# A change to a kernel

A Trainium2 kernel in raw Bass. Each change is traced through the code before it is run; then its result is given, and at the end why.

## The kernel

This version passes the check below. Parts that the changes do not touch are left out, as marked.

~~~python
import math
from contextlib import ExitStack
import concourse.bass as bass
from concourse import mybir
P = 128
ALU = mybir.AluOpType
ACT = mybir.ActivationFunctionType
F32 = mybir.dt.float32
F32R = mybir.dt.float32r
I32 = mybir.dt.int32
AX_X = mybir.AxisListType.X
HEAD_DIM = 32
HEADS_PER_GROUP = P // HEAD_DIM
TOK = 512
SUB = TOK // P
EPS = 1e-5
MASK_BIAS = -10000.0
class Memory:
# ... lines 19 to 24 left out
    def sbuf(self, name, shape, dtype=F32):
        return self.stack.enter_context(self.nc.sbuf_tensor(f"{self.phase}_{name}", shape, dtype))
    def psum(self, name, shape):
        return self.stack.enter_context(self.nc.psum_tensor(f"{self.phase}_{name}", shape, F32))
    def sem(self, name):
        self.sems.append(self.nc.alloc_semaphore(f"{self.phase}_{name}"))
        return self.sems[-1]
# ... lines 32 to 44 left out
def token_phase(nc, name, x_in, ln_w, ln_b, attn=None, proj_w=None, x_out=None, v_w=None, v_out=None,
                qk=(), xn_out=None):
    dim = x_in.shape[1]
    tiles = x_in.shape[0] // TOK
# ... lines 49 to 59 left out
    with ExitStack() as stack:
# ... lines 61 to 66 left out
        identity = m.sbuf("identity", [P, P])
# ... lines 68 to 85 left out
        turned = m.psum("turned", [P, 4, TOK])
# ... lines 87 to 114 left out
        with nc.Block() as block:
# ... lines 116 to 286 left out
            def _(dve):
                def norm(t, u):
                    dve.wait_ge(x_loaded[u], 16 * (t // 2 + 1))
                    for s in range(SUB):
                        if proj_w is not None:
                            dve.wait_ge(proj_done, SUB * t + s + 1)
                            nc.vector.tensor_tensor(x[:, u, s], turned[:, s], x[:, u, s], ALU.add).then_inc(x_ready, 1)
# ... lines 294 to 301 left out
                    def var_of(a, b):
                        dve.wait_ge(moments_done, SUB * t + b)
                        nc.vector.tensor_scalar(var[:, a:b], moments[:, a:b, 1], EPS, None, ALU.add).then_inc(var_done, 1)
                    half = SUB // 2
                    for s in range(half):
                        stats_of(s)
                    dve.wait_ge(stats_done, SUB * t + half)
# ... lines 309 to 318 left out
                    for s in range(SUB):
                        nc.vector.tensor_scalar(xn[:, u, s], x[:, u, s], moments[:, s, 0:1], rstd[:, s:s + 1],
                                                ALU.subtract, ALU.mult).then_inc(xn_ready, 1)
# ... lines 322 to 326 left out
                def low_parts(t, items):
                    for n in items:
                        if n < n_v:
                            dve.wait_ge(result_done, t * n_out + n + 1)
                            dve.wait_ge(v_stored[n], 16 * t)
                            nc.vector.tensor_copy(v_sb[:, n], result[:, n % 4]).then_inc(result_read, 1)
# ... lines 333 to 346 left out
                    nc.vector.tensor_tensor(w_low[:, k], w_raw[:, k % 2], w_high[:, k].bitcast(F32),
                                            ALU.subtract).then_inc(w_ready, 1)
                    if k == 0:
                        norm(0, 0)
                low_turned(0, 0)
                body(0, 0, True)
                body(1, 1, True)
                with dve.Fori(1, tiles // 2 - 1) as pair:
                    body(2 * pair, 0, True)
# ... lines 356 to 422 stand in the diff
        first_read = m.sem("first_read")
        row_max_done = m.sem("row_max_done")
        turned = m.sem("turned")
        max_high_done = m.sem("max_high_done")
        second_done = m.sem("second_done")
        exp_done = m.sem("exp_done")
        pair_done = m.sem("pair_done")
        weighted_done = m.sem("weighted_done")
        total_done = m.sem("total_done")
        inverse_done = m.sem("inverse_done")
# ... lines 433 to 439 stand in the diff
                return
            if alone and not isinstance(value, int):
# ... lines 442 to 449 stand in the diff
                def stacked(dst, src, parts, rows, cols, sem):
                    for j, part in enumerate(parts):
                        sp.dma_start(dst[j * HEAD_DIM:(j + 1) * HEAD_DIM].bitcast(F32),
# ... lines 453 to 487 stand in the diff
                def load_max(i):
                    ge(sp, first_read, n_reads * (i + 1), alone=True)
# ... lines 490 to 667 stand in the diff
                    exponentials(i)
            @block.vector
            def _(dve):
                for par in range(2):
# ... lines 672 to 696 stand in the diff
                        ge(dve, turned, i)
# ... lines 698 to 733 stand in the diff
    chunks = dim // P
    pieces = next(n for n in range(-(-keys // P), keys) if keys % n == 0)
    piece = keys // pieces
    assert keys <= TOK
    with ExitStack() as stack:
        m = Memory(nc, stack, "context")
        raw = m.sbuf("raw", [P, 2, chunks, dim])
        w_high = m.sbuf("w_high", [P, 2, chunks, dim], F32R)
        w_low = m.sbuf("w_low", [P, 2, chunks, dim], F32R)
        c_raw = m.sbuf("c_raw", [P, chunks, keys])
        c_high = m.sbuf("c_high", [P, chunks, keys], F32R)
        c_low = m.sbuf("c_low", [P, chunks, keys], F32R)
        k_high = m.sbuf("k_high", [P, chunks, keys], F32R)
        k_low = m.sbuf("k_low", [P, chunks, keys], F32R)
        v_sb = m.sbuf("v_sb", [P, pieces, dim])
        mask_raw = m.sbuf("mask_raw", [batches, batch_keys], I32)
        bias = m.sbuf("bias", [batches, batch_keys])
        bias_high = m.sbuf("bias_high", [batches, batch_keys], F32R)
        bias_low = m.sbuf("bias_low", [batches, batch_keys], F32R)
        result = m.psum("result", [P, 4 + pieces, TOK])
# ... lines 754 to 763 left out
        with nc.Block() as block:
            @block.sync
            def _(sp):
# ... lines 767 to 771 left out
                for part, src in ((0, bias_high), (1, bias_low)):
                    sp.dma_start(mask_rows[:, part], src[:].bitcast(F32)).then_inc(stored, 16)
                for g in range(chunks):
                    sp.wait_ge(result_ready, g + 1)
                    for part, src in ((0, k_high), (1, k_low)):
                        sp.dma_start(k_t[part, g * P:(g + 1) * P, :], src[:, g].bitcast(F32)).then_inc(stored, 16)
                for n in range(pieces):
                    sp.wait_ge(result_ready, chunks + n + 1)
                    sp.dma_start(v[n * piece:(n + 1) * piece, :], v_sb[0:piece, n]).then_inc(stored, 16)
                sp.wait_ge(stored, 16 * (2 + 2 * chunks + pieces))
            @block.scalar
            def _(act):
# ... lines 784 to 788 left out
                for g in range(chunks):
                    act.wait_ge(product_done, g + 1)
                    nc.scalar.activation(k_high[:, g], result[:, g, 0:keys], ACT.Copy).then_inc(k_high_done, 1)
            @block.vector
            def _(dve):
# ... lines 794 to 800 left out
                nc.vector.tensor_scalar(bias[:], mask_raw[:], -1.0, 1.0, ALU.mult, ALU.add).then_inc(bias_done, 1)
                dve.wait_ge(bias_done, 1)
                nc.vector.tensor_scalar(bias[:], bias[:], MASK_BIAS * math.sqrt(HEAD_DIM), None,
                                        ALU.mult).then_inc(bias_done, 1)
# ... lines 805 to 816 left out
            def _(pe):
                pe.wait_ge(split_done, 2)
                for g in range(chunks):
                    for c in range(chunks):
                        cols = slice(g * P, (g + 1) * P)
                        mm = product(nc, result[:, g, 0:keys], (w_high[:, 0, c, cols], w_low[:, 0, c, cols]),
# ... lines 823 to 825 left out
                for n in range(pieces):
                    for c in range(chunks):
                        cols = slice(n * piece, (n + 1) * piece)
# ... lines 829 to 831 left out
def mlp_phase(nc, x_in, xn, w1, b1, w2, b2, out):
    dim, hidden = w1.shape
    tiles = x_in.shape[0] // TOK
    chunks = dim // P
    steps = hidden // P
    lag = 2
    per_set = 4
    sets = steps // per_set
    ring = 4
    slots = 2
    with ExitStack() as stack:
# ... lines 843 to 881 left out
        with nc.Block() as block:
# ... lines 883 to 917 left out
            def _(pe):
                def first_product(t, u, j):
# ... lines 920 to 926 left out
                    for c in range(chunks):
                        mm = product(nc, hidden_sum[:, j % ring],
# ... lines 929 to 931 left out
                def second_product(t, j):
# ... lines 933 to 935 left out
                    for s in range(SUB):
                        if j == 0 and not (isinstance(t, int) and t == 0):
                            pe.wait_ge(out_done, SUB * (t - 1) + s + 1)
                        cols = slice(s * P, (s + 1) * P)
                        mm = product(nc, out_sum[:, s], (h_high[:, j % slots, cols], h_low[:, j % slots, cols]),
# ... lines 941 to 954 left out
            def _(act):
                def gelu(t, j):
                    act.wait_ge(hidden_done, steps * t + j + 1)
                    if not (isinstance(t, int) and t == 0 and j < 2):
                        act.wait_ge(h_ready, steps * t + j - 1)
# ... lines 960 to 973 left out
            def _(dve):
                def split_h(t, j):
                    dve.wait_ge(gelu_done, steps * t + j + 1)
                    if not (isinstance(t, int) and t == 0 and j < slots):
                        dve.wait_ge(h_used, steps * t + j - slots + 1)
                    nc.vector.tensor_copy(h_high[:, j % slots], h[:, j % 2]).then_inc(h_high_done, 1)
                    dve.wait_ge(h_high_done, steps * t + j + 1)
                    nc.vector.tensor_tensor(h_low[:, j % slots], h[:, j % 2], h_high[:, j % slots].bitcast(F32),
                                            ALU.subtract).then_inc(h_ready, 1)
                def add_bias(t, u):
                    dve.wait_ge(x_loaded[u], 16 * (t // 2 + 1))
                    for s in range(SUB):
                        nc.vector.tensor_tensor(x[:, u, s], x[:, u, s], b2_row[:], ALU.add).then_inc(bias_added, 1)
                def finish(t, u):
                    dve.wait_ge(h_used, steps * (t + 1))
                    dve.wait_ge(bias_added, SUB * (t + 1))
                    for s in range(SUB):
                        nc.vector.tensor_tensor(x[:, u, s], out_sum[:, s], x[:, u, s], ALU.add).then_inc(out_done, 1)
# ... lines 992 to 1005 left out
                finish(tiles - 1, 1)
def transformer_block(nc, x, ctx_t, mask, ln0_w, ln0_b, wq, wk, wv, sa_w, ln1_w, ln1_b, cq_w, ck_w, cv_w, ca_w,
                      ln2_w, ln2_b, fc1_w, fc1_b, fc2_w, fc2_b, out):
    tokens, dim = x.shape
    batches, batch_keys = mask.shape
    def scratch(name, shape):
        return nc.dram_tensor(name, shape, F32, kind="Internal").ap()
    q_t = scratch("q_t", [2, dim, tokens])
    k_t = scratch("k_t", [2, dim, tokens])
    v = scratch("v", [tokens, dim])
    self_t = scratch("self_t", [2, dim, tokens])
    x1 = scratch("x1", [tokens, dim])
    cq_t = scratch("cq_t", [2, dim, tokens])
    ck_t = scratch("ck_t", [2, dim, batches * batch_keys])
    cv = scratch("cv", [batches * batch_keys, dim])
    mask_rows = scratch("mask_rows", [batches, 2, batch_keys])
    cross_t = scratch("cross_t", [2, dim, tokens])
# ... lines 1023 to 1032 stand in the diff
    import numpy as np
    import concourse.bacc as bacc
    from concourse.bass_utils import run_bass_kernel_spmd
    def arr(name):
        return np.asarray(inputs[name])
    def turned(a):
        return np.ascontiguousarray(a.T)
    def columns(a):
        return np.ascontiguousarray(a.reshape(-1, P).T)
    x = arr("x")
    batches, length, dim = x.shape
    w = {k: arr(f"L0_xattn_{k}") for k in ("ln0_w", "ln0_b", "qkv_w", "sa_proj_w", "ln1_w", "ln1_b", "q_w", "k_w", "v_w",
                                           "ca_proj_w", "ln2_w", "ln2_b", "fc1_w", "fc1_b", "fc2_w", "fc2_b")}
    arrays = {
        "x": np.ascontiguousarray(x.reshape(batches * length, dim)),
        "ctx_t": turned(arr("ctx_1024").reshape(-1, dim)),
        "mask": np.ascontiguousarray(arr("mask_BxS2_ik0")),
        "ln0_w": columns(w["ln0_w"]), "ln0_b": columns(w["ln0_b"]),
        "wq": turned(w["qkv_w"][0:dim]), "wk": turned(w["qkv_w"][dim:2 * dim]), "wv": turned(w["qkv_w"][2 * dim:]),
        "sa_w": turned(w["sa_proj_w"]),
        "ln1_w": columns(w["ln1_w"]), "ln1_b": columns(w["ln1_b"]),
        "cq_w": turned(w["q_w"]), "ck_w": turned(w["k_w"]), "cv_w": turned(w["v_w"]), "ca_w": turned(w["ca_proj_w"]),
# ... lines 1055 to 1065 left out
~~~

## The check

Each version is built for the chip and then run in the instruction-level simulator with its race detector on. The run must end, and the outputs must be finite and agree with the reference within bounds. A version can fail by a data race, a semaphore race, a deadlock, NaN or inf, wrong values, a read of memory that it has not written, or a refusal by the build. The simulator fills memory that was never written with NaN and refuses most reads of bytes that still belong to an earlier tile.

## Change 1, to the kernel above

~~~diff
--- before.py
+++ after.py
@@ -356,67 +356,103 @@
                     body(2 * pair + 1, 1, True)
                 body(tiles - 2, 0, True)
                 body(tiles - 1, 1, False)
-def attention_phase(nc, name, q_t, k_t, v, out, keys, mask_rows=None):
+def attention_phase(nc, name, q_t, k_t, v, out, keys, tiles_per_stage, mask_rows=None):
     tokens = q_t.shape[2]
     batches = k_t.shape[2] // keys
     features = q_t.shape[1]
     groups_per_batch = features // P
-    tiles_per_batch = tokens // batches // TOK
+    r_tiles = tiles_per_stage
+    span = r_tiles * TOK
+    stages_per_group = tokens // batches // span
     groups = batches * groups_per_batch
-    stages = groups * tiles_per_batch
+    stages = groups * stages_per_group
     heads = HEADS_PER_GROUP
     scale = 1.0 / math.sqrt(HEAD_DIM)
     masked = mask_rows is not None
     base = 3 * HEAD_DIM
     score_rows = base + (2 if masked else 0)
     exp_rows = score_rows + 2
+    long = keys >= TOK
     n_k = -(-keys // P)
     width = keys // n_k
-    assert width * n_k == keys
+    assert width * n_k == keys and n_k % 2 == 0
+    steps = r_tiles * n_k
     sets = [list(range(k, min(k + 4, n_k))) for k in range(0, n_k, 4)]
-    long = keys >= TOK
+    head_sets = [[a] for a in range(heads)] if long else [list(range(heads))]
+    item_banks = 2 if long else 1
     if long:
-        items = [(a, s, k0) for a in range(heads) for s in range(SUB) for k0 in range(0, keys, TOK)]
+        items = [(a, s, k0) for a in range(heads) for s in range(r_tiles * SUB) for k0 in range(0, keys, 2 * TOK)]
     else:
-        items = [(a, s, 0) for a in range(heads) for s in range(0, SUB, 2)]
+        items = [(a, s, 0) for a in range(heads) for s in range(0, r_tiles * SUB, 2)]
     n_items = len(items)
     per_head = n_items // heads
     n_reads = n_items + 1
-    items_per_key_tile = -(-n_items // max(1, n_k - 3)) if long else n_items // n_k
-    p_slots = 4 if long else n_k
-    pairs = n_k // 2 if long else 0
-    n_sums = pairs or n_k
-    v_lag = 2 if long else 1
-    sum_lag = 4 if long else 1
+    n_max = heads * r_tiles * SUB
+    p_slots = 4
+    pairs = n_k // 2
+    n_pairs = r_tiles * pairs
+    n_acc = 2 if r_tiles > 1 else 1
+    v_lag = 2
+    sum_lag = 4
+    due = [[] for _ in range(2 * steps)]
+    for t in range(steps):
+        due[t + v_lag].append(("weigh", t))
+    for p in range(n_pairs):
+        r, k = p // pairs, p % pairs
+        at = r * n_k + 2 * k + sum_lag
+        if n_acc == 1:
+            at = min(at, (r + 1) * n_k + v_lag - 1)
+        due[at].append(("add_up", p))
+    schedule = []
+    n_parts = 2 * n_items
+    done = 0
+    for t in range(steps):
+        jobs = [(what, n, -1) for what, n in due[t + steps]] + [(what, n, 0) for what, n in due[t]]
+        quota = -(-n_parts * (t + 1) // max(steps - 3, 1))
+        for a in range(heads):
+            schedule.append(("second", t * heads + a, 0))
+            upto = min(n_parts, done + -(-(quota - done) * 1 // (heads - a)))
+            schedule += [("first", n, 1) for n in range(done, upto)]
+            done = upto
+            if jobs and a % 2 == 1:
+                take = len(jobs) if a == heads - 1 else -(-len(jobs) // 2)
+                schedule += jobs[:take]
+                jobs = jobs[take:]
+            if done == n_parts and ("turn", 0, 1) not in schedule:
+                schedule.append(("turn", 0, 1))
+    tail = [(what, n, 0) for t in range(steps, 2 * steps) for what, n in due[t]]
+    def ends_tile(what, n):
+        return what == "add_up" and n % pairs == pairs - 1
+    late_tiles = [n // pairs for what, n, _ in tail if ends_tile(what, n)]
     with ExitStack() as stack:
         m = Memory(nc, stack, name)
         k_move = m.sbuf("k_move", [P, heads, keys], F32R)
         k_hold = m.sbuf("k_hold", [P, heads, keys], F32R)
-        q_hold = m.sbuf("q_hold", [P, heads, TOK], F32R)
-        q_move = m.sbuf("q_move", [P, 2, heads, TOK], F32R)
+        q_hold = m.sbuf("q_hold", [P, heads, span], F32R)
+        q_move = m.sbuf("q_move", [P, 2, heads, span], F32R)
         v_sb = m.sbuf("v_sb", [P, n_k, P])
         expo = m.sbuf("expo", [P, p_slots, heads, TOK])
-        pair_sum = m.sbuf("pair_sum", [P, 2, heads, TOK]) if pairs else None
+        pair_sum = m.sbuf("pair_sum", [P, 2, heads, TOK])
         ones = m.sbuf("ones", [P, HEAD_DIM])
         identity = m.sbuf("identity", [P, P])
-        part_max = m.sbuf("part_max", [P, heads * SUB, keys // TOK]) if long else None
-        row_max = m.sbuf("row_max", [P, heads * SUB])
-        max_high = m.sbuf("max_high", [heads * SUB, P], F32R)
-        max_low = m.sbuf("max_low", [heads * SUB, P], F32R)
+        part_max = m.sbuf("part_max", [P, n_max, keys // (2 * TOK)]) if long else None
+        row_max = m.sbuf("row_max", [P, n_max])
+        max_high = m.sbuf("max_high", [n_max, P], F32R)
+        max_low = m.sbuf("max_low", [n_max, P], F32R)
         inverse = m.sbuf("inverse", [P, TOK])
         mean = m.sbuf("mean", [P, TOK])
-        mean_high = m.sbuf("mean_high", [P, TOK], F32R)
-        mean_low = m.sbuf("mean_low", [P, TOK], F32R)
-        first = m.psum("first", [P, 2, TOK])
-        second = m.psum("second", [P, 4, TOK])
-        weighted = m.psum("weighted", [P, TOK])
-        total = m.psum("total", [P, TOK])
+        mean_high = m.sbuf("mean_high", [P, 2, TOK], F32R)
+        mean_low = m.sbuf("mean_low", [P, 2, TOK], F32R)
+        first = m.psum("first", [P, 2, item_banks * TOK])
+        second = m.psum("second", [P, 2, TOK])
+        weighted = m.psum("weighted", [P, n_acc, TOK])
+        total = m.psum("total", [P, n_acc, TOK])
         ident_done = m.sem("ident_done")
         constant_rows = m.sem("constant_rows")
-        k_move_loaded = [m.sem(f"k_move_loaded{a}") for a in range(heads)]
+        k_move_loaded = [m.sem(f"k_move_loaded{h}") for h in range(len(head_sets))]
         k_hold_loaded = [m.sem(f"k_hold_loaded{j}") for j in range(len(sets))]
         v_loaded = [m.sem(f"v_loaded{j}") for j in range(len(sets))]
-        q_hold_loaded = [m.sem(f"q_hold_loaded{a}") for a in range(heads)]
+        q_hold_loaded = [m.sem(f"q_hold_loaded{h}") for h in range(len(head_sets))]
         q_move_loaded = m.sem("q_move_loaded")
         max_loaded = m.sem("max_loaded")
         first_done = m.sem("first_done")
@@ -433,7 +469,7 @@
         mean_done = m.sem("mean_done")
         mean_high_done = m.sem("mean_high_done")
         mean_ready = m.sem("mean_ready")
-        out_stored = m.sem("out_stored")
+        out_stored = [m.sem(f"out_stored{u}") for u in range(2)]
         waits_passed = m.sem("waits_passed")
         def ge(eng, sem, value, alone=False):
             if isinstance(value, int) and value <= 0:
@@ -442,8 +478,7 @@
                 wait_alone(eng, sem, value, waits_passed)
             else:
                 eng.wait_ge(sem, value)
-        k_move_count = 16 * (3 + masked)
-        k_hold_count = 16 * (3 + masked)
+        k_count = 16 * (3 + masked)
         with nc.Block() as block:
             @block.sync
             def _(sp):
@@ -453,35 +488,38 @@
                                      src[part, rows, cols].rearrange("(a d) t -> d a t", d=HEAD_DIM)).then_inc(sem, 16)
                 def group_of(g):
                     return g // groups_per_batch, g % groups_per_batch
-                def load_k_move(g, a):
+                def mask_of(b, n_heads, k0, n):
+                    return mask_rows[b, :, k0:k0 + n].unsqueeze(1).to_broadcast([2, n_heads, n])
+                def load_k_move(g, h):
                     b, group = group_of(g)
-                    stacked(k_move[:, a:a + 1], k_t, (0, 0, 1), bass.ds(group * P + a * HEAD_DIM, HEAD_DIM),
-                            bass.ds(b * keys, keys), k_move_loaded[a])
+                    a, n = head_sets[h][0], len(head_sets[h])
+                    stacked(k_move[:, a:a + n], k_t, (0, 0, 1), bass.ds(group * P + a * HEAD_DIM, n * HEAD_DIM),
+                            bass.ds(b * keys, keys), k_move_loaded[h])
                     if masked:
-                        sp.dma_start(k_move[base:base + 2, a].bitcast(F32), mask_rows[b]).then_inc(k_move_loaded[a], 16)
+                        sp.dma_start(k_move[base:base + 2, a:a + n].bitcast(F32), mask_of(b, n, 0, keys)).then_inc(
+                            k_move_loaded[h], 16)
                 def load_k_hold(g, j):
                     b, group = group_of(g)
                     k0, n = sets[j][0] * width, len(sets[j]) * width
                     stacked(k_hold[:, :, k0:k0 + n], k_t, (0, 0, 1), bass.ds(group * P, P),
                             bass.ds(b * keys + k0, n), k_hold_loaded[j])
                     if masked:
-                        sp.dma_start(k_hold[base:base + 2, :, k0:k0 + n].bitcast(F32),
-                                     mask_rows[b, :, k0:k0 + n].unsqueeze(1).to_broadcast([2, heads, n])
-                                     ).then_inc(k_hold_loaded[j], 16)
+                        sp.dma_start(k_hold[base:base + 2, :, k0:k0 + n].bitcast(F32), mask_of(b, heads, k0, n)).then_inc(
+                            k_hold_loaded[j], 16)
                 def load_v(g, j):
                     b, group = group_of(g)
                     k0, n = sets[j][0], len(sets[j])
                     sp.dma_start(v_sb[0:width, k0:k0 + n],
                                  v[bass.ds(b * keys + k0 * width, n * width), bass.ds(group * P, P)]
                                  .rearrange("(k p) d -> p k d", p=width)).then_inc(v_loaded[j], 16)
-                def query_slice(i):
-                    g = i // tiles_per_batch
-                    b, group = group_of(g)
-                    return group, bass.ds(b * (tiles_per_batch * TOK) + (i % tiles_per_batch) * TOK, TOK)
-                def load_q_hold(i, a):
+                def query_slice(i, r=0, n=span):
+                    b, group = group_of(i // stages_per_group)
+                    return group, bass.ds(b * (tokens // batches) + (i % stages_per_group) * span + r * TOK, n)
+                def load_q_hold(i, h):
                     group, cols = query_slice(i)
-                    stacked(q_hold[:, a:a + 1], q_t, (0, 1, 0), bass.ds(group * P + a * HEAD_DIM, HEAD_DIM), cols,
-                            q_hold_loaded[a])
+                    a, n = head_sets[h][0], len(head_sets[h])
+                    stacked(q_hold[:, a:a + n], q_t, (0, 1, 0), bass.ds(group * P + a * HEAD_DIM, n * HEAD_DIM), cols,
+                            q_hold_loaded[h])
                 def load_q_move(i):
                     group, cols = query_slice(i)
                     stacked(q_move[:, i % 2], q_t, (0, 1, 0), bass.ds(group * P, P), cols, q_move_loaded)
@@ -490,178 +528,187 @@
                     for row, src in ((score_rows, max_high), (score_rows + 1, max_low)):
                         sp.dma_start(q_move[row:row + 1, i % 2].rearrange("o a (s t) -> o (a s) t", t=P).bitcast(F32),
                                      src[:].bitcast(F32)).then_inc(max_loaded, 16)
-                def store_out(i):
-                    ge(sp, mean_ready, i + 1, alone=True)
-                    group, cols = query_slice(i)
+                def store_out(i, r):
+                    n = i * r_tiles + r
+                    ge(sp, mean_ready, n + 1, alone=True)
+                    group, cols = query_slice(i, r, TOK)
+                    u = r % 2 if r_tiles > 1 else 0
                     for part, src in ((0, mean_high), (1, mean_low)):
-                        sp.dma_start(out[part, bass.ds(group * P, P), cols], src[:].bitcast(F32)).then_inc(out_stored, 16)
+                        sp.dma_start(out[part, bass.ds(group * P, P), cols], src[:, u].bitcast(F32)).then_inc(
+                            out_stored[u], 16)
                 def stage(i, g, qt):
+                    first_one = isinstance(i, int) and i == 0
                     last = isinstance(i, int) and i == stages - 1
                     last2 = isinstance(i, int) and i >= stages - 2
-                    new_next = qt == tiles_per_batch - 1 and not last
-                    new_after = qt == tiles_per_batch - 2 and not last2
-                    load_max(i)
-                    if qt == 0 and not (isinstance(g, int) and g == 0):
-                        ge(sp, weighted_done, n_k * i, alone=True)
-                        load_v(g, len(sets) - 1)
+                    new_next = (qt + 1) % stages_per_group == 0 and not last
+                    new_after = (qt + 2) % stages_per_group == 0 and not last2
+                    after = (i + 2) // stages_per_group if isinstance(i, int) or stages_per_group == 1 else g + 1
                     if not last:
-                        ge(sp, second_done, heads * n_k * i, alone=True)
+                        ge(sp, second_done, heads * steps * i, alone=True)
                         ge(sp, q_move_loaded, 48 * (i + 1), alone=True)
                         load_q_move(i + 1)
-                    if not (isinstance(i, int) and i == 0):
-                        store_out(i - 1)
-                    for j in range(max(heads, len(sets))):
-                        if not last2 and j < heads:
-                            ge(sp, first_done, n_items * (i + 1) + per_head * (j + 1), alone=True)
+                    if not first_one:
+                        for r in late_tiles:
+                            store_out(i - 1, r)
+                        if qt == 0:
+                            ge(sp, weighted_done, steps * i, alone=True)
+                            load_v(g, len(sets) - 1)
+                    for r in range(r_tiles - len(late_tiles)):
+                        store_out(i, r)
+                    for j in range(max(len(head_sets), len(sets))):
+                        if not last2 and j < len(head_sets):
+                            ge(sp, first_done, n_items * (i + 1) + per_head * (head_sets[j][-1] + 1), alone=True)
                             load_q_hold(i + 2, j)
                             if new_after:
-                                load_k_move(g + 1, j)
+                                load_k_move(after, j)
+                        if j == max(len(head_sets), len(sets)) - 1 and not last:
+                            load_max(i + 1)
                         if new_next and j < len(sets):
-                            ge(sp, second_done, heads * (n_k * i + sets[j][-1] + 1), alone=True)
+                            ge(sp, second_done, heads * (steps * i + steps - n_k + sets[j][-1] + 1), alone=True)
                             load_k_hold(g + 1, j)
                             if j > 0:
-                                ge(sp, weighted_done, n_k * i + sets[j - 1][-1] + 1, alone=True)
+                                ge(sp, weighted_done, steps * i + steps - n_k + sets[j - 1][-1] + 1, alone=True)
                                 load_v(g + 1, j - 1)
-                sp.wait_ge(constant_rows, 4 + 2 * masked)
-                for a in range(heads):
-                    load_q_hold(0, a)
-                    load_k_move(0, a)
+                sp.wait_ge(constant_rows, 6)
+                for h in range(len(head_sets)):
+                    load_q_hold(0, h)
+                    load_k_move(0, h)
+                load_q_move(0)
                 for j in range(len(sets)):
                     load_k_hold(0, j)
                     load_v(0, j)
-                load_q_move(0)
-                for a in range(heads):
-                    sp.wait_ge(first_done, per_head * (a + 1))
-                    load_q_hold(1, a)
-                for qt in range(tiles_per_batch):
-                    stage(qt, 0, qt)
-                with sp.Fori(1, groups - 1) as g:
-                    for qt in range(tiles_per_batch):
-                        stage(g * tiles_per_batch + qt, g, qt)
-                for qt in range(tiles_per_batch):
-                    stage((groups - 1) * tiles_per_batch + qt, groups - 1, qt)
-                store_out(stages - 1)
-                sp.wait_ge(out_stored, 32 * stages)
+                for h in range(len(head_sets)):
+                    sp.wait_ge(first_done, per_head * (head_sets[h][-1] + 1))
+                    load_q_hold(1, h)
+                    if stages_per_group == 1:
+                        load_k_move(1, h)
+                load_max(0)
+                peel = max(1, 2 // stages_per_group)
+                for g in range(peel):
+                    for qt in range(stages_per_group):
+                        stage(g * stages_per_group + qt, g, qt)
+                with sp.Fori(peel, groups - 2) as g:
+                    for qt in range(stages_per_group):
+                        stage(g * stages_per_group + qt, g, qt)
+                for g in range(groups - 2, groups):
+                    for qt in range(stages_per_group):
+                        stage(g * stages_per_group + qt, g, qt)
+                for r in late_tiles:
+                    store_out(stages - 1, r)
+                for u in range(n_acc):
+                    sp.wait_ge(out_stored[u], 32 * stages * r_tiles // n_acc)
             @block.gpsimd
             def _(pool):
                 make_identity(nc, pool, identity, ident_done)
                 def add_pairs(i):
-                    for k in range(pairs):
-                        ge(pool, exp_done, heads * (n_k * i + 2 * k + 2))
-                        ge(pool, total_done, pairs * i + k - 1)
-                        nc.gpsimd.tensor_tensor(pair_sum[:, k % 2], expo[:, 2 * k % p_slots],
-                                                expo[:, (2 * k + 1) % p_slots], ALU.add).then_inc(pair_done, 1)
-                if pairs:
-                    add_pairs(0)
-                    with pool.Fori(1, stages) as i:
-                        add_pairs(i)
+                    for p in range(n_pairs):
+                        t = 2 * p
+                        ge(pool, exp_done, heads * (steps * i + t + 2))
+                        ge(pool, total_done, n_pairs * i + p - 1)
+                        nc.gpsimd.tensor_tensor(pair_sum[0:width, p % 2], expo[0:width, t % p_slots],
+                                                expo[0:width, (t + 1) % p_slots], ALU.add).then_inc(pair_done, 1)
+                add_pairs(0)
+                with pool.Fori(1, stages) as i:
+                    add_pairs(i)
             @block.tensor
             def _(pe):
-                def first_pass(i, n):
+                def first_pass(i, part):
+                    n, half = part // 2, part % 2
                     a, s, k0 = items[n]
-                    if n % per_head == 0:
-                        ge(pe, q_hold_loaded[a], 48 * (i + 1))
-                        ge(pe, k_move_loaded[a], k_move_count * (i // tiles_per_batch + 1))
-                    ge(pe, first_read, n_reads * i + (n - 1 if n > 1 else 0))
+                    if half == 0:
+                        for h, members in enumerate(head_sets):
+                            if a == members[0] and n % per_head == 0:
+                                ge(pe, q_hold_loaded[h], 48 * (i + 1))
+                                ge(pe, k_move_loaded[h], k_count * (i // stages_per_group + 1))
+                        ge(pe, first_read, n_reads * i + (n - 1 if n > 1 else 0))
                     if long:
-                        mm = nc.tensor.matmul(first[:, n % 2], q_hold[0:score_rows, a, s * P:(s + 1) * P],
-                                              k_move[0:score_rows, a, k0:k0 + TOK], start=True, stop=True)
+                        mm = nc.tensor.matmul(first[:, n % 2, half * TOK:(half + 1) * TOK],
+                                              q_hold[0:score_rows, a, s * P:(s + 1) * P],
+                                              k_move[0:score_rows, a, k0 + half * TOK:k0 + (half + 1) * TOK],
+                                              start=True, stop=True)
                     else:
-                        for part in range(2):
-                            mm = nc.tensor.matmul(first[:, n % 2, part * keys:(part + 1) * keys],
-                                                  q_hold[0:score_rows, a, (s + part) * P:(s + part + 1) * P],
-                                                  k_move[0:score_rows, a], start=True, stop=True)
-                    mm.then_inc(first_done, 1)
+                        mm = nc.tensor.matmul(first[:, n % 2, half * keys:(half + 1) * keys],
+                                              q_hold[0:score_rows, a, (s + half) * P:(s + half + 1) * P],
+                                              k_move[0:score_rows, a], start=True, stop=True)
+                    if half == 1:
+                        mm.then_inc(first_done, 1)
                 def turn_max(i):
                     ge(pe, row_max_done, i + 1)
-                    nc.tensor.transpose(first[0:heads * SUB, 0, 0:P], row_max[:], identity[:]).then_inc(turned, 1)
-                def second_pass(i, k, a):
-                    n = heads * k + a
-                    if a == 0:
+                    nc.tensor.transpose(first[0:n_max, 0, 0:P], row_max[:], identity[:]).then_inc(turned, 1)
+                def second_pass(i, n):
+                    t, a = n // heads, n % heads
+                    r, k = t // n_k, t % n_k
+                    if a == 0 and r == 0:
                         for j, tiles in enumerate(sets):
                             if k == tiles[0]:
-                                ge(pe, k_hold_loaded[j], k_hold_count * (i // tiles_per_batch + 1))
-                    if k == 0 and a == 0:
+                                ge(pe, k_hold_loaded[j], k_count * (i // stages_per_group + 1))
+                    if n == 0:
                         ge(pe, q_move_loaded, 48 * (i + 1))
                         ge(pe, max_loaded, 32 * (i + 1))
-                    ge(pe, exp_done, heads * n_k * i + n - 3)
-                    nc.tensor.matmul(second[0:width, n % 4], k_hold[0:exp_rows, a, k * width:(k + 1) * width],
-                                     q_move[0:exp_rows, i % 2, a], start=True, stop=True).then_inc(second_done, 1)
-                def weigh(i, k):
-                    for j, tiles in enumerate(sets):
-                        if k == tiles[0]:
-                            ge(pe, v_loaded[j], 16 * (i // tiles_per_batch + 1))
+                    ge(pe, exp_done, heads * steps * i + n - 1)
+                    nc.tensor.matmul(second[0:width, n % 2], k_hold[0:exp_rows, a, k * width:(k + 1) * width],
+                                     q_move[0:exp_rows, i % 2, a, r * TOK:(r + 1) * TOK],
+                                     start=True, stop=True).then_inc(second_done, 1)
+                def weigh(i, t):
+                    r, k = t // n_k, t % n_k
+                    if r == 0:
+                        for j, tiles in enumerate(sets):
+                            if k == tiles[0]:
+                                ge(pe, v_loaded[j], 16 * (i // stages_per_group + 1))
                     if k == 0:
-                        ge(pe, mean_done, i)
-                    for a in range(heads):
-                        ge(pe, exp_done, heads * (n_k * i + k) + a + 1)
-                        cols = slice(a * HEAD_DIM, (a + 1) * HEAD_DIM)
-                        mm = nc.tensor.matmul(weighted[cols], v_sb[0:width, k, cols], expo[0:width, k % p_slots, a],
-                                              start=k == 0, stop=k == n_k - 1)
-                    mm.then_inc(weighted_done, 1)
-                def add_up(i, k):
-                    if k == 0:
-                        ge(pe, inverse_done, i)
-                    if pairs:
-                        ge(pe, pair_done, pairs * i + k + 1)
+                        ge(pe, mean_done, i * r_tiles + r - n_acc + 1)
+                    ge(pe, exp_done, heads * (steps * i + t) + heads)
                     for a in range(heads):
                         cols = slice(a * HEAD_DIM, (a + 1) * HEAD_DIM)
-                        src = pair_sum[0:width, k % 2, a] if pairs else expo[0:width, k % p_slots, a]
-                        mm = nc.tensor.matmul(total[cols], ones[0:width], src, start=k == 0, stop=k == n_sums - 1)
+                        mm = nc.tensor.matmul(weighted[cols, r % n_acc], v_sb[0:width, k, cols],
+                                              expo[0:width, t % p_slots, a], start=k == 0, stop=k == n_k - 1)
+                    mm.then_inc(weighted_done, 1)
+                def add_up(i, p):
+                    r, k = p // pairs, p % pairs
+                    if k == 0:
+                        ge(pe, inverse_done, i * r_tiles + r - n_acc + 1)
+                    ge(pe, pair_done, n_pairs * i + p + 1)
+                    for a in range(heads):
+                        cols = slice(a * HEAD_DIM, (a + 1) * HEAD_DIM)
+                        mm = nc.tensor.matmul(total[cols, r % n_acc], ones[0:width], pair_sum[0:width, p % 2, a],
+                                              start=k == 0, stop=k == pairs - 1)
                     mm.then_inc(total_done, 1)
-                due = [[] for _ in range(n_k + sum_lag)]
-                for k in range(n_k):
-                    due[k + v_lag].append((weigh, k))
-                for k in range(n_sums):
-                    at = (2 * k if pairs else k) + sum_lag
-                    due[min(at, n_k + v_lag - 1)].append((add_up, k))
                 def stage(i, with_last, with_next):
-                    n = 0
-                    for k in range(n_k):
-                        for a in range(heads):
-                            second_pass(i, k, a)
-                            todo = items_per_key_tile // heads + (1 if a < items_per_key_tile % heads else 0)
-                            if with_next and n < n_items:
-                                for _ in range(min(todo, n_items - n)):
-                                    first_pass(i + 1, n)
-                                    n += 1
-                                if n == n_items:
-                                    pass
-                        if with_next and n >= n_items and n < 10 ** 6:
+                    for what, n, of in schedule:
+                        if of == -1 and not with_last or of == 1 and not with_next:
+                            continue
+                        if what == "second":
+                            second_pass(i, n)
+                        elif what == "first":
+                            first_pass(i + 1, n)
+                        elif what == "turn":
                             turn_max(i + 1)
-                            n = 10 ** 6
-                        if with_last and k + n_k < len(due):
-                            for what, j in due[k + n_k]:
-                                what(i - 1, j)
-                        for what, j in due[k]:
-                            what(i, j)
+                        elif what == "weigh":
+                            weigh(i + of, n)
+                        else:
+                            add_up(i + of, n)
                 pe.wait_ge(ident_done, 2)
-                pe.wait_ge(constant_rows, 4 + 2 * masked)
-                for n in range(n_items):
+                pe.wait_ge(constant_rows, 6)
+                for n in range(n_parts):
                     first_pass(0, n)
                 turn_max(0)
                 stage(0, False, True)
                 with pe.Fori(1, stages - 1) as i:
                     stage(i, True, True)
                 stage(stages - 1, True, False)
-                for k in range(n_k, len(due)):
-                    for what, j in due[k]:
-                        what(stages - 1, j)
+                for what, n, _ in tail:
+                    (weigh if what == "weigh" else add_up)(stages - 1, n)
             @block.scalar
             def _(act):
                 def exponentials(i):
-                    for k in range(n_k):
-                        if pairs:
-                            ge(act, weighted_done, n_k * i + k - p_slots + 1)
-                            if k % 2 == 0:
-                                ge(act, pair_done, pairs * i + (k - p_slots) // 2 + 1)
-                        else:
-                            ge(act, weighted_done, n_k * i + k - p_slots + 1)
-                            ge(act, total_done, n_k * i + k - p_slots + 1)
+                    for t in range(steps):
+                        ge(act, weighted_done, steps * i + t - p_slots + 1)
+                        if t % 2 == 0:
+                            ge(act, pair_done, n_pairs * i + (t - p_slots) // 2 + 1)
                         for a in range(heads):
-                            n = heads * k + a
-                            ge(act, second_done, heads * n_k * i + n + 1)
-                            nc.scalar.activation(expo[0:width, k % p_slots, a], second[0:width, n % 4], ACT.Exp,
+                            n = heads * t + a
+                            ge(act, second_done, heads * steps * i + n + 1)
+                            nc.scalar.activation(expo[0:width, t % p_slots, a], second[0:width, n % 2], ACT.Exp,
                                                  scale=scale).then_inc(exp_done, 1)
                 exponentials(0)
                 with act.Fori(1, stages) as i:
@@ -672,25 +719,24 @@
                     nc.vector.memset(q_move[base:base + 4, par].bitcast(F32), 1.0).then_inc(constant_rows, 1)
                 nc.vector.memset(k_hold[base:base + 4].bitcast(F32), -1.0).then_inc(constant_rows, 1)
                 nc.vector.memset(ones[:], 1.0).then_inc(constant_rows, 1)
-                if masked:
-                    nc.vector.memset(q_hold[base:base + 4].bitcast(F32), 1.0).then_inc(constant_rows, 1)
-                    nc.vector.memset(k_move[base:base + 4].bitcast(F32), 0.0).then_inc(constant_rows, 1)
-                def maxima(i, some):
-                    for n in some:
-                        a, s, k0 = items[n]
-                        ge(dve, first_done, n_items * i + n + 1)
-                        if n == 0 and long:
+                nc.vector.memset(q_hold[base:base + 4].bitcast(F32), 1.0).then_inc(constant_rows, 1)
+                nc.vector.memset(k_move[base:base + 4].bitcast(F32), 0.0).then_inc(constant_rows, 1)
+                def maxima(i, n):
+                    a, s, k0 = items[n]
+                    ge(dve, first_done, n_items * i + n + 1)
+                    if long:
+                        if n == 0:
                             ge(dve, row_max_done, i)
-                        if n == 0 and not long:
+                        k = k0 // (2 * TOK)
+                        nc.vector.tensor_reduce(part_max[:, a * r_tiles * SUB + s, k:k + 1], first[:, n % 2],
+                                                AX_X, ALU.max).then_inc(first_read, 1)
+                    else:
+                        if n == 0:
                             ge(dve, turned, i)
-                        if long:
-                            nc.vector.tensor_reduce(part_max[:, a * SUB + s, k0 // TOK:k0 // TOK + 1], first[:, n % 2],
-                                                    AX_X, ALU.max).then_inc(first_read, 1)
-                        else:
-                            nc.vector.tensor_reduce(
-                                row_max[:, a * SUB + s:a * SUB + s + 2],
-                                first[:, n % 2, 0:2 * keys].rearrange("p (s k) -> p s k", k=keys),
-                                AX_X, ALU.max).then_inc(first_read if n < n_items - 1 else row_max_done, 1)
+                        at = a * r_tiles * SUB + s
+                        nc.vector.tensor_reduce(
+                            row_max[:, at:at + 2], first[:, n % 2, 0:2 * keys].rearrange("p (s k) -> p s k", k=keys),
+                            AX_X, ALU.max).then_inc(first_read if n < n_items - 1 else row_max_done, 1)
                 def split_max(i):
                     if long:
                         ge(dve, first_read, n_reads * i + n_items)
@@ -698,36 +744,46 @@
                         nc.vector.tensor_reduce(row_max[:], part_max[:], AX_X, ALU.max).then_inc(row_max_done, 1)
                     ge(dve, max_loaded, 32 * i)
                     ge(dve, turned, i + 1)
-                    nc.vector.tensor_copy(max_high[:], first[0:heads * SUB, 0, 0:P]).then_inc(max_high_done, 1)
+                    nc.vector.tensor_copy(max_high[:], first[0:n_max, 0, 0:P]).then_inc(max_high_done, 1)
                     ge(dve, max_high_done, i + 1)
-                    nc.vector.tensor_tensor(max_low[:], first[0:heads * SUB, 0, 0:P], max_high[:].bitcast(F32),
+                    nc.vector.tensor_tensor(max_low[:], first[0:n_max, 0, 0:P], max_high[:].bitcast(F32),
                                             ALU.subtract).then_inc(first_read, 1 if long else 2)
-                def divide(i):
-                    ge(dve, total_done, n_sums * (i + 1))
-                    ge(dve, weighted_done, n_k * (i + 1))
-                    ge(dve, mean_done, i)
-                    nc.vector.reciprocal(inverse[:], total[:]).then_inc(inverse_done, 1)
-                    ge(dve, inverse_done, i + 1)
-                    ge(dve, mean_ready, i)
-                    nc.vector.tensor_tensor(mean[:], weighted[:], inverse[:], ALU.mult).then_inc(mean_done, 1)
-                    ge(dve, mean_done, i + 1)
-                    ge(dve, out_stored, 32 * i)
-                    nc.vector.tensor_copy(mean_high[:], mean[:]).then_inc(mean_high_done, 1)
-                    ge(dve, mean_high_done, i + 1)
-                    nc.vector.tensor_tensor(mean_low[:], mean[:], mean_high[:].bitcast(F32),
+                def divide(i, r):
+                    n = i * r_tiles + r
+                    u = r % n_acc
+                    ge(dve, total_done, n_pairs * i + pairs * (r + 1))
+                    ge(dve, weighted_done, steps * i + n_k * (r + 1))
+                    ge(dve, mean_done, n)
+                    nc.vector.reciprocal(inverse[:], total[:, u]).then_inc(inverse_done, 1)
+                    ge(dve, inverse_done, n + 1)
+                    ge(dve, mean_ready, n)
+                    nc.vector.tensor_tensor(mean[:], weighted[:, u], inverse[:], ALU.mult).then_inc(mean_done, 1)
+                    ge(dve, mean_done, n + 1)
+                    ge(dve, out_stored[u], 32 * (i * (r_tiles // n_acc) + r // n_acc))
+                    nc.vector.tensor_copy(mean_high[:, u], mean[:]).then_inc(mean_high_done, 1)
+                    ge(dve, mean_high_done, n + 1)
+                    nc.vector.tensor_tensor(mean_low[:, u], mean[:], mean_high[:, u].bitcast(F32),
                                             ALU.subtract).then_inc(mean_ready, 1)
-                before = min(n_items, 2 * items_per_key_tile)
-                maxima(0, range(n_items))
+                def stage(i, with_last, with_next):
+                    for what, n, of in schedule:
+                        if of == -1 and not with_last or of == 1 and not with_next:
+                            continue
+                        if what == "first" and n % 2 == 1:
+                            maxima(i + 1, n // 2)
+                        elif what == "turn":
+                            split_max(i + 1)
+                        elif ends_tile(what, n):
+                            divide(i + of, n // pairs)
+                for n in range(n_items):
+                    maxima(0, n)
                 split_max(0)
-                maxima(1, range(n_items))
-                split_max(1)
+                stage(0, False, True)
                 with dve.Fori(1, stages - 1) as i:
-                    maxima(i + 1, range(before))
-                    divide(i - 1)
-                    maxima(i + 1, range(before, n_items))
-                    split_max(i + 1)
-                divide(stages - 2)
-                divide(stages - 1)
+                    stage(i, True, True)
+                stage(stages - 1, True, False)
+                for what, n, _ in tail:
+                    if ends_tile(what, n):
+                        divide(stages - 1, n // pairs)
 def context_phase(nc, ctx_t, mask, k_w, v_w, k_t, v, mask_rows):
     dim, keys = ctx_t.shape
     batches, batch_keys = mask.shape
@@ -1023,10 +1079,10 @@
     x2 = scratch("x2", [tokens, dim])
     xn_t = scratch("xn_t", [2, dim, tokens])
     token_phase(nc, "qkv", x, ln0_w, ln0_b, v_w=wv, v_out=v, qk=[(wq, q_t), (wk, k_t)])
-    attention_phase(nc, "self", q_t, k_t, v, self_t, tokens // batches)
+    attention_phase(nc, "self", q_t, k_t, v, self_t, tokens // batches, 1)
     context_phase(nc, ctx_t, mask, ck_w, cv_w, ck_t, cv, mask_rows)
     token_phase(nc, "mid", x, ln1_w, ln1_b, attn=self_t, proj_w=sa_w, x_out=x1, qk=[(cq_w, cq_t)])
-    attention_phase(nc, "cross", cq_t, ck_t, cv, cross_t, batch_keys, mask_rows)
+    attention_phase(nc, "cross", cq_t, ck_t, cv, cross_t, batch_keys, 4, mask_rows)
     token_phase(nc, "late", x1, ln2_w, ln2_b, attn=cross_t, proj_w=ca_w, x_out=x2, xn_out=xn_t)
     mlp_phase(nc, x2, xn_t, fc1_w, fc1_b, fc2_w, fc2_b, out)
 def kernel(**inputs):
~~~

### Trace

1. The hunks in order.
   - Signature: `tiles_per_stage`, `span`, `stages_per_group`, `steps`, `head_sets`. Non-masked attention now also sets the constant rows of `q_hold` and `k_move`.
   - `due`, `schedule`, `tail`, `late_tiles`: one job order for TensorE and VectorE.
   - Allocations: `q_hold`/`q_move` widen to `span`. `first`, `second`, `weighted`, `total` change banks. `mean_high`/`mean_low` get two slots, and `out_stored` two semaphores.
   - SP: stage order, prologue, peel, stores per tile. Pool: pair sums always. PE, ACT, DVE: counts in `steps`, `n_pairs`, tiles. Calls: 1 for self, 4 for cross.

2. Sizes. `turned[:, s]` added to `x[:, u, s]` implies dim 512, so four groups per batch. Cross with span 2048 needs length at least 2048. A self length of 4096 would need 128 KiB for the old `k_move` and `k_hold` alone, plus 80 KiB and more beside them, so length is 2048. Self: `n_k`=16, `steps`=16, `stages_per_group`=4. Cross keys fit `2*keys` in a bank, so at most 256. An even `n_k` then gives 2. Batch and key counts are not printed, so the assert's parity rests on left-out inputs; the trace continues with `n_k`=2, `steps`=8, `stages_per_group`=1.

3. Space. Self SBUF is 32+32+8+16+8+32+16 KiB plus about 14, near 158. Cross: 4+4+32+64+1+32+16 plus about 15, near 168. Both are below 208. PSUM self: `first` 4 banks, `second` 2, `weighted` 1, `total` 1, making 8. Cross: 2+2+2+2, also 8. Each matmul output stays in one bank. VectorE's 1024-column read spans two banks, which are contiguous within the tensor.

4. Constants. Increments are two for `q_move`, one each for `k_hold`, `ones`, `q_hold`, `k_move`: six. The waits say 6. Rows 96 and 97 of `k_move` receive the mask after that wait on SP.

5. Schedule, self. `n_items`=32, `n_parts`=64. Quotas are ceil(64(t+1)/13), reaching 64 at t=12, where `turn` follows. `weigh` 15 and `add_up` 7 are both due at 17, weigh first. `late_tiles` is [0], so the tile finishes at step 1 of the next stage. `total` is rewritten at step 4 after `inverse_done` reaches i.

6. Schedule, cross. There are 32 items; quota reaches 64 at t=4. `weigh` t is due at t+2; `add_up` 0..3 at 4, 6, 8, 10. `late_tiles` is [2, 3]. At step 2 of a stage the jobs are `add_up` 3 of i-1, then `weigh` 0 of i.

7. Can SP deadlock by storing late tiles before `load_v`? `store_out(i - 1, 3)` needs `divide(i-1, 3)`, which needs that `add_up` 3. PE issues it after a=1 of step 2, while `weigh(i, 0)`, the first user of the new V, comes after a=3. `weigh` 7 of i-1 was at step 1, so `weighted_done >= steps * i` is met. DVE's earlier jobs need parts PE has already issued and stores that stand in SP stage i-1. The chain runs forward.

8. Do the early stores block SP? `store_out(i, 1)` needs the divide at step 6. Before that on DVE stands `split_max(i + 1)` at step 4, needing `max_loaded` 32(i+1), issued in SP stage i-1. `divide(i, 0)` needs `out_stored[0]` at 64i, which ends with `store_out(i-1, 2)` earlier in the same SP stage. `divide(i, 1)` needs `store_out(i-1, 3)`, likewise earlier. Then SP loads `q_hold` for i+2, `k_move`, the maxima of i+1 and `k_hold`. PE wants these in stage i+1, and their waits name only events of stage i.

9. Accumulators. `weigh` at k=0 waits `mean_done >= N - n_acc + 1`. For N=4i+2 that is 4i+1, the divide of tile 4i, which used the same bank; its `add_up` is at step 4 and this weigh at step 6. N=4i+3 waits 4i+2, the divide at step 6, and runs in the next stage. `total` follows by `inverse_done`. In cross, PE and DVE therefore use different accumulator banks at any one time. Heads write separate quadrants, so their starts do not clear each other, as the Trainium skill's PSUM page gives the zero region.

10. Rings across stages. `expo` slot t%4 with 8 or 16 steps continues evenly. At t=0 ACT waits `n_pairs*i - 1`: slots hold steps 8i-4 and 8i-3, pair 4i-2, so count 4i-1 is exact. `weighted_done` 8i-3 covers step 8i-4. `pair_sum` waits for total p-2 with 4 or 8 pairs, even. `second` n waits n-1 exponentials, thus n-2 is finished; 32 or 64 per stage keeps parity.

11. PE against ACT: `weigh` t comes at step t+2, ACT needs it at t+4. Pair m-2 is needed at ACT step 2m and needs total m-4, issued at step 2m-4. No cycle.

12. `first`. Waiting happens only on half 0; item n waits `n - 1` reads, so n-2 is read. `first_done` rises on half 1. Both cross halves share a bank, and the second start clears only bits, leaving the first half's data. Reads per stage are 31+2 or 32+1, both 33. `turn_max` writes slot 0 after `row_max_done`, and the next stage waits 33. The guard on `row_max` in long `split_max` is the `ge(dve, turned, i)` printed between two hunks.

13. Loads. `q_hold(i+2)` waits 32(i+2) first products in cross, all reads of i+1. The prologue loads `k_move` 0 and 1, and stage i loads i+2: counts match `k_count*(i+1)`. For self, qt=2 loads g+1. `k_hold` waits `steps - n_k + sets[j][-1] + 1`, the last tile's use; for cross this is 8. `q_move(i+1)` waits the seconds of i-1, and `load_max(i+1)` follows it.

14. Could two in-flight loads share a semaphore and release a wait early, which the Trainium skill's DMA page warns of? Each next load waits for consumers that themselves waited for the previous full count; `q_move` waits 48(i+1) explicitly. `out_stored[u]` counts 32 per tile, and a store of N cannot precede its divide. Final totals: 32·stages self, 64·stages per slot cross.

15. Shapes. `n_max` is 64 for cross: `row_max` [128,64] transposes to [64,128], and the DMA destination views (a s)=64 by 128. The index `a * r_tiles * SUB + s` matches it. `pair_sum` on GpSimd touches only SBUF, limited to `width` written partitions.

16. Loops. Cross peels two groups and ends with two; trips are `groups - 4`, possibly none if there is one batch. That, and `% 1` on a loop value, depend on the builder and show no fault in the printed lines.

17. Weighing. No fault was found. The riskiest access is the reuse of `v_sb` and the accumulator banks across cross stages, closed by `ge(sp, weighted_done, steps * i, alone=True)` and the `mean_done` wait. The forecast is a pass, with residual doubt in unprinted sizes and builder behaviour.

Verdict before the run: it passes the check (chance of passing: 82 in 100).

### Result

The version passed the check.

## Why change 1 passed

A near version deadlocked:

~~~text
DeadlockException: Deadlock detected!
simulate(): machine quiescent with 6 timeline(s) still parked — deadlock:
  Core 0: DVE waits for PE, PE waits for SP, SP waits for DVE.
  The program has branches, so an instruction said to be still to come may never run.
  Core 0: DVE is stuck at I-9785 (EventSemaphore, just before kernel.py:734): cross_first_done (Sem108) is 64 and must be >= 65. PE I-8692 (Matmult, kernel.py:627) would add 1, but comes 9 instructions after I-8661, where PE is stuck; 31 more instructions would add to it.
[cut]
~~~

From that version to this one:

~~~diff
--- before.py
+++ after.py
@@ -424,4 +424,5 @@
     def ends_tile(what, n):
         return what == "add_up" and n % pairs == pairs - 1
+    late_tiles = [n // pairs for what, n, _ in tail if ends_tile(what, n)]
     with ExitStack() as stack:
         m = Memory(nc, stack, name)
@@ -548,9 +549,10 @@
                         load_q_move(i + 1)
                     if not first_one:
-                        store_out(i - 1, r_tiles - 1)
+                        for r in late_tiles:
+                            store_out(i - 1, r)
                         if qt == 0:
                             ge(sp, weighted_done, steps * i, alone=True)
                             load_v(g, len(sets) - 1)
-                    for r in range(r_tiles - 1 if not long else 0):
+                    for r in range(r_tiles - len(late_tiles)):
                         store_out(i, r)
                     for j in range(max(len(head_sets), len(sets))):
@@ -592,5 +594,6 @@
                     for qt in range(stages_per_group):
                         stage(g * stages_per_group + qt, g, qt)
-                store_out(stages - 1, r_tiles - 1)
+                for r in late_tiles:
+                    store_out(stages - 1, r)
                 for u in range(n_acc):
                     sp.wait_ge(out_stored[u], 32 * stages * r_tiles // n_acc)
~~~

The easiest place to break is the SP stage order for cross attention, where stores stand ahead of the loads the next stage needs. With four tiles per stage and, by the trace's sizes, `n_k` of 2, `add_up` falls due at 4, 6, 8 and 10 against `steps` = 8. Tiles 2 and 3 therefore finish in the next stage. `late_tiles` is [2, 3], and `for r in range(r_tiles - len(late_tiles))` stores only tiles 0 and 1 in their own stage.

The near version stored tiles 0, 1 and 2 there. `store_out(0, 2)` needs `divide(0, 2)`, which DVE reaches only in stage 1. In that stage `maxima(2, 0)` comes first and waits for `first_done` 65, which is the printed wait. PE must pass the first `second_pass` of stage 1 before it issues that product. That call waits first for `k_hold_loaded[0]` and later for `max_loaded` 64, and both `load_k_hold(1, 0)` and `load_max(1)` stand behind the blocked store on SP. This is the printed cycle of DVE, PE and SP. The shown part of the message does not name PE's or SP's semaphore, so the exact waits are read from the code. For PE, the printed distance of 9 instructions fits the `k_hold_loaded` wait: three more waits and a matmul end `second_pass`, then three waits and two matmuls lead to the increment. The `max_loaded` wait would be only 7 before it. The printed 64, and 1 + 31 increments to come, fit 32 items per stage.

The rule comes from the code: an in-order queue must not wait for a result that needs a load later on the same queue.

On a chip. No chip run of this version is shown, and a pass in the simulator leaves that open.

The trace in hindsight. Steps 6 and 8 decided it. Step 6 derived late tiles [2, 3]. Step 8 showed that the early stores depend on divides at steps 4 and 6 of the same stage, ahead of the loads for the next stage. Step 7 covered the late stores before `load_v`. The pass settles step 16's doubt about the builder and step 2's about the parity assert. The near version's counts support the 32 items per stage. Step 2's sizes rested on left-out inputs. The trace does not walk PE's `k_hold_loaded` and `max_loaded` waits, the PE link of the near version's cycle; it covers them only by saying PE wants `k_hold` and the maxima in stage i+1.

To carry over. When a software-pipelined stage comes to hold several tiles, work out for each tile whether its last job falls in this stage or the next. Then check that no store of a late tile stands on the load queue before a load which that later stage needs ahead of the tile's last job.
